# A change to a kernel

A Trainium2 kernel in raw Bass. Each change is traced through the code before it is run; then its result is given, and at the end why.

## The inputs

From the reference program:

~~~python
kernel_name = 'mk_perceiver_d2_seqx_r4_3bd6bf'
~~~

The reference program's inputs, by name, type and shape:

~~~text
x: float32 [1, 128, 256]
ctx_1024: float32 [1, 12544, 256]
mask_BxS2_bk0: bool [1, 12544]
L0_xattn_Wq: float32 [256, 1024]
L0_xattn_Wkv: float32 [256, 2048]
L0_xattn_Wo: float32 [1024, 256]
L0_xattn_bo: float32 [256]
L0_attn_alpha: float32 []
L0_attn_Wq: float32 [256, 256]
L0_attn_bq: float32 [256]
L0_attn_Wk: float32 [256, 256]
L0_attn_bk: float32 [256]
L0_attn_Wv: float32 [256, 256]
L0_attn_bv: float32 [256]
L0_attn_W_o: float32 [16, 16, 16]
L0_attn_Wfc: float32 [256, 256]
L0_attn_bfc: float32 [256]
L0_ffn_Wg: float32 [256, 8]
L0_ffn_bg: float32 [8]
L0_ffn_W1: float32 [8, 256, 512]
L0_ffn_b1: float32 [8, 512]
L0_ffn_W2: float32 [8, 512, 256]
L0_ffn_b2: float32 [8, 256]
L1_xattn_W: float32 [256, 256]
L1_xattn_b: float32 [256]
L1_attn_W_xproj: float32 [256, 96]
L1_attn_W_dt: float32 [64, 256]
L1_attn_b_dt: float32 [256]
L1_attn_A_log: float32 [256, 16]
L1_attn_D: float32 [256]
L1_ffn_gate_w: float32 [32, 256]
L1_ffn_gate_bias: float32 [32]
L1_ffn_expert_gate: float32 [32, 128, 256]
L1_ffn_expert_up: float32 [32, 128, 256]
L1_ffn_expert_down: float32 [32, 256, 128]
L1_ffn_shared_gate: float32 [256, 256]
L1_ffn_shared_up: float32 [256, 256]
L1_ffn_shared_down: float32 [256, 256]
~~~

## The kernel

This version passes the check below. Parts that the changes do not touch are left out, as marked.

~~~python
from contextlib import ExitStack
import concourse.bass as bass
from concourse import mybir
F32 = mybir.dt.float32
F32R = mybir.dt.float32r
BF16 = mybir.dt.bfloat16
I32 = mybir.dt.int32
U8 = mybir.dt.uint8
ALU = mybir.AluOpType
ACT = mybir.ActivationFunctionType
AX_X = mybir.AxisListType.X
P = 128
D = 256
KT = D // P
EPS = 1e-5
BIG = 1e30
NT = 7
CK = NT * P
HK = CK // 2
H0, DH0 = 16, 64
# ... lines 21 to 28 left out
def build(nc, t, out):
    with ExitStack() as top:
        def sb(name, shape, dt=F32, ctx=top):
            return ctx.enter_context(nc.sbuf_tensor(name, shape, dt))
        ps = top.enter_context(nc.psum_tensor("ps", [P, 8, 512], F32))
        named = {}
        def sem(name):
            if name not in named:
                named[name] = top.enter_context(nc.semaphore(name))
            return named[name]
# ... lines 39 to 44 left out
        def keep(name, shape, dt=F32):
            v[name] = sb(name, shape, dt)
            return v[name]
# ... lines 48 to 52 left out
        vare = keep("vare", [P, 1])
        minus_half = keep("minus_half", [P, 1])
        rstd = keep("rstd", [P, 1])
# ... lines 56 to 65 stand in the diff
        keep("zero", [P, 1])
        def norm_vector(dve, n):
            if n > 0:
# ... lines 69 to 73 left out
            nc.vector.tensor_scalar(xn[:, :], res[:, :], mv[:, 0:1], rstd[:, 0:1], ALU.subtract,
# ... lines 75 to 137 left out
    return ps[:, 0:2, :].rearrange("p b (m q) -> p (b m) q", q=P)
def stage_context(nc, t, sb, sem, link, ps, norms, v):
    norm_vector, norm_pool, norm_tensor = norms
# ... lines 141 to 149 stand in the diff
    PAIRS = H0 // 2
    V_AT = (0, 1, 2, 3, 4, 5, 7)
    v_steps = [u for u in range(steps - HG) if u % HG in V_AT]
    LG = 2 * KT
    later_at = [steps - 8, steps - 7, steps - 6, steps - 5, steps - 2, steps - 1]
    with ExitStack() as keep:
        U = sb("U", [P, H0, P], F32, keep)
        den = sb("den", [P, H0], F32, keep)
        rden = sb("rden", [P, H0], F32, keep)
        qh = sb("qh", [P, PAIRS, P], F32R, keep)
        ql = sb("ql", [P, PAIRS, P], F32R, keep)
        Kh = sb("Kh", [P, RING, CK], F32R, keep)
# ... lines 162 to 170 stand in the diff
        nmx = sb("nmx", [P, 1], F32, keep)
        al = sb("al", [P, 8], F32, keep)
        rs = sb("rs", [P, 8], F32, keep)
# ... lines 174 to 177 left out
        with ExitStack() as at_end:
            wo = sb("wo", [P, PAIRS, D], F32, at_end)
            oT = sb("oT", [P, PAIRS, P], F32, at_end)
        V0 = sb("V0", [P, NT, HG, P], F32R, keep)
        with ExitStack() as at_start:
            wq = sb("wq", [P, KT, W], F32, at_start)
            wk = sb("wk", [P, KT, W], F32, at_start)
# ... lines 185 to 197 stand in the diff
            return (p // 2) % RING, slice((p % 2) * HK, (p % 2 + 1) * HK)
        wx_first = Vraw[:, 0, :].rearrange("p (k n) -> p k n", k=KT)
        def v_high(g, i):
            return V[g % 2][:, i, :, 0:DH0]
        def v_low(g, i):
            return V[g % 2][:, i, :, DH0:P]
        def by_row(x):
            return x.rearrange("p t (s q) -> p s t q", s=2)
        def by_head(x):
            return x.rearrange("p (h c) -> p h c", c=DH0)
        with nc.Block() as block:
            @block.sync
            def _(sp):
                sp.dma_start(res[:, :], t["x"]).then_inc(sem("x_in"), 16)
                sp.dma_start(raw[:, :, :], t["ctxT"][0]).then_inc(sem("rawT_in"), 16)
# ... lines 213 to 220 left out
                sp.dma_start(v["bx"][:, :], t["bx"]).then_inc(sem("wx_early"), 16)
                sp.dma_start(v["brow"][:, :], t["brow"]).then_inc(sem("post_in"), 16)
                for c in range(1, chunks + 2):
# ... lines 224 to 237 stand in the diff
                    b = c % 2
                    pool.wait_ge(sem("rawT_in"), 16 * (c + 1))
                    if c >= 2:
                        pool.wait_ge(sem("piece_done"), H0 * (c - 1))
                    nc.gpsimd.tensor_copy(cTh[b][:, :, :], raw[:, :, :]).then_inc(sem("cT_split"), 1)
                    pool.wait_ge(sem("cT_split"), 2 * c + 1)
                    nc.gpsimd.tensor_tensor(cTl[b][:, :, :], raw[:, :, :], cTh[b][:, :, :].bitcast(F32),
                                            ALU.subtract).then_inc(sem("cT_split"), 1)
                def split_quarters(c):
                    b, quarter = c % 2, HK
                    pool.wait_ge(sem("rawT_in"), 16 * (c + 1))
                    pool.wait_ge(sem("piece_done"), H0 * (c - 1))
# ... lines 250 to 253 left out
                    ins.then_inc(sem("cT_split"), 1)
                    pool.wait_ge(sem("cT_split"), 2 * c + 1)
# ... lines 256 to 260 left out
                    ins.then_inc(sem("cT_split"), 1)
                def split_weight(w, high, low, arrived, split):
                    pool.wait_ge(sem(arrived), 32)
                    link(pool, nc.gpsimd.tensor_copy(high[:, :, right], w[:, :, right]), "pool_chain")
                    nc.gpsimd.tensor_tensor(low[:, :, right], w[:, :, right], high[:, :, right].bitcast(F32),
                                            ALU.subtract).then_inc(sem(split), 1)
                def split_values(j):
                    g, i = j // NT + 1, j % NT
                    pool.wait_ge(sem("vraw_ready"), j + 1)
                    if g == 1:
# ... lines 271 to 273 left out
                        pool.wait_ge(sem("wk_right"), 1)
                        pool.wait_ge(sem("wv_right"), 1)
                    else:
                        pool.wait_ge(sem("pv_done"), HG * (g - 1))
                    link(pool, nc.gpsimd.tensor_copy(v_high(g, i), by_head(Vraw[:, j % 2, :])), "pool_chain")
                    nc.gpsimd.tensor_tensor(v_low(g, i), by_head(Vraw[:, j % 2, :]), v_high(g, i).bitcast(F32),
                                            ALU.subtract).then_inc(sem("v_split"), 1)
                link(pool, nc.gpsimd.memset(v["zero"][:, :], 0.0), "pool_chain")
                link(pool, nc.gpsimd.memset(v["ident"][:, :], 0.0), "pool_chain")
                nc.gpsimd.affine_select(out=v["ident"][:, :], in_=v["ident"][:, :], compare_op=ALU.not_equal,
                                        fill=1.0, base=0, pattern=[[1, P]],
                                        channel_multiplier=-1).then_inc(sem("ident_ready"), 1)
# ... lines 286 to 288 left out
                split_weight(wk, wkh, wkl, "wk_in", "wk_right")
                pool.wait_ge(sem("wx_early"), 32)
                link(pool, nc.gpsimd.tensor_copy(v["d_wxh"][:, :, :], wx_first), "pool_chain")
                nc.gpsimd.tensor_tensor(v["d_wxl"][:, :, :], wx_first, v["d_wxh"][:, :, :].bitcast(F32),
                                        ALU.subtract).then_inc(sem("wx_split"), 1)
                split_context(1)
                link(pool, nc.gpsimd.memset(v["ones"][:, :], 1.0), "pool_chain")
                link(pool, nc.gpsimd.memset(v["hmask"][:, :], 1.0), "pool_chain")
                link(pool, nc.gpsimd.affine_select(out=v["hmask"][:, :], in_=v["hmask"][:, :], compare_op=ALU.is_ge,
                                                   fill=0.0, base=0, pattern=[[-DH1, HPT]],
# ... lines 299 to 313 stand in the diff
                nc.scalar.copy(cTh[0][:, :, :], raw[:, :, :]).then_inc(sem("cT_split"), 1)
                act.wait_ge(sem("wk_in"), 16)
                nc.scalar.copy(wkh[:, :, left], wk[:, :, left]).then_inc(sem("wk_left"), 1)
                act.wait_ge(sem("wv_in"), 16)
                nc.scalar.copy(wvh[:, :, left], wv[:, :, left]).then_inc(sem("wv_left"), 1)
                def high_parts(p):
                    act.wait_ge(sem("piece_done"), p + 1)
                    if p // 2 >= RING:
                        act.wait_ge(sem("scores_done"), p // 2 - RING + 1)
                    slot, cols = piece_of(p)
                    nc.scalar.copy(Kh[:, slot, cols], ps[:, piece_bank(p), 0:HK]).then_inc(sem("kh_ready"), 1)
                def exp_step(u):
                    par, h, b = (u // H0) % 2, u % H0, u % 8
                    act.wait_ge(sem("max_done"), u + 1)
                    if u >= 8:
# ... lines 329 to 335 stand in the diff
                    act.wait_ge(sem("wx_early"), 32)
                    m, cols = (G % LG) // 2, slice((G % 2) * HK, (G % 2 + 1) * HK)
                    nc.scalar.activation(v["d_kT"][G // LG][:, m, cols], ps[:, bank, 0:HK], ACT.Relu,
                                         bias=v["bx"][:, m:m + 1], scale=1.0).then_inc(sem("dkT_ready"), 1)
                for p in range(AHEAD):
                    high_parts(p)
                    if p == 1:
                        act.wait_ge(sem("q_done"), 1)
                        nc.scalar.activation(qh[:, :, :], q_ps(ps), ACT.Copy, scale=SCALE).then_inc(sem("qh_ready"), 1)
                for i in range(NT):
                    act.wait_ge(sem("v_done"), i + 1)
# ... lines 347 to 376 stand in the diff
            def _(dve):
                nc.vector.memset(U[:, :, :].rearrange("p h c -> p (h c)"), 0.0)
                nc.vector.memset(den[:, :], 0.0)
                link(dve, nc.vector.memset(nm[:, :, :].rearrange("p a h -> p (a h)"), BIG), "post_chain")
                dve.wait_ge(sem("x_in"), 16)
                norm_vector(dve, 0)
                def low_parts(p):
                    dve.wait_ge(sem("kh_ready"), p + 1)
                    slot, cols = piece_of(p)
                    nc.vector.tensor_tensor(Kl[:, slot, cols], ps[:, piece_bank(p), 0:HK], Kh[:, slot, cols].bitcast(F32),
                                            ALU.subtract).then_inc(sem("kl_ready"), 1)
                def max_step(u):
                    par, h = (u // H0) % 2, u % H0
                    dve.wait_ge(sem("max_done"), u)
                    dve.wait_ge(sem("scores_done"), u // 2 + 1)
                    nc.vector.tensor_reduce(nmx[:, :], S[u % 2], mybir.AxisListType.XY, ALU.max,
                                            negate=True).then_inc(sem("chunk_max"), 1)
                    dve.wait_ge(sem("chunk_max"), u + 1)
                    nc.vector.tensor_scalar(nm[:, par, h:h + 1], nmx[:, :], nm[:, 1 - par, h:h + 1], None,
# ... lines 396 to 408 stand in the diff
                    dve.wait_ge(sem("u_added"), steps - H0 + h + 2)
                    nc.vector.reciprocal(rden[:, h:h + 2], den[:, h:h + 2])
                    link(dve, nc.vector.tensor_tensor(U[:, h:h + 2, 0:DH0], U[:, h:h + 2, 0:DH0], U[:, h:h + 2, DH0:P],
                                                      ALU.add), "post_chain")
                    nc.vector.tensor_tensor(U[:, h, :].rearrange("p (s c) -> p s c", s=2), U[:, h:h + 2, 0:DH0],
                                            rden[:, h:h + 2].unsqueeze(2).broadcast_to([P, 2, DH0]),
                                            ALU.mult).then_inc(sem("U_scaled"), 1)
                dve.wait_ge(sem("cT_split"), 1)
                nc.vector.tensor_tensor(cTl[0][:, :, :], raw[:, :, :], cTh[0][:, :, :].bitcast(F32),
                                        ALU.subtract).then_inc(sem("cT_split"), 1)
                dve.wait_ge(sem("wk_left"), 1)
                nc.vector.tensor_tensor(wkl[:, :, left], wk[:, :, left], wkh[:, :, left].bitcast(F32),
                                        ALU.subtract).then_inc(sem("wk_left"), 1)
                dve.wait_ge(sem("wv_left"), 1)
                nc.vector.tensor_tensor(wvl[:, :, left], wv[:, :, left], wvh[:, :, left].bitcast(F32),
                                        ALU.subtract).then_inc(sem("wv_left"), 1)
                for p in range(AHEAD):
                    low_parts(p)
                    if p == 1:
                        dve.wait_ge(sem("qh_ready"), 1)
                        nc.vector.scalar_tensor_tensor(ql[:, :, :], q_ps(ps), SCALE, qh[:, :, :].bitcast(F32), ALU.mult,
                                                       ALU.subtract).then_inc(sem("ql_ready"), 1)
                for i in range(NT):
                    dve.wait_ge(sem("first_vh"), i + 1)
                    nc.vector.tensor_tensor(v_low(0, i), by_head(ps[:, first_bank(i), :]), v_high(0, i).bitcast(F32),
                                            ALU.subtract).then_inc(sem("first_vl"), 1)
# ... lines 435 to 467 stand in the diff
                nc.vector.tensor_tensor(res[:, :], res[:, :], ps[:, 0, 0:D], ALU.add).then_inc(sem("res_ready"), 1)
            @block.tensor
            def _(pe):
# ... lines 471 to 474 left out
                def project_q():
                    pe.wait_ge(sem("wq_in"), 16)
                    for m in range(PAIRS):
# ... lines 478 to 481 left out
                def piece(p):
                    c, m, half, n = p // H0, (p % H0) // 2, p % 2, 0
                    for w, x in ((wkh, cTh[c % 2]), (wkh, cTl[c % 2]), (wkl, cTh[c % 2])):
                        if p % H0 == 0 and n == KT:
                            pe.wait_ge(sem("cT_split"), 2 * c + 2)
                        if p == 0 and n == 2 * KT:
                            pe.wait_ge(sem("wk_left"), 2)
                        for k in range(KT):
                            mm = nc.tensor.matmul(ps[:, piece_bank(p), 0:HK], w[:, k, m * P:(m + 1) * P],
                                                  x[:, k, half * HK:(half + 1) * HK],
                                                  start=(n == 0), stop=(n == 3 * KT - 1))
                            n += 1
                    mm.then_inc(sem("piece_done"), 1)
                def values(g, i, bank):
                    c, n = g // 2, 0
                    cols = (left, right)[g % 2]
                    for x, w in ((cTh[c % 2], wvh), (cTl[c % 2], wvh), (cTh[c % 2], wvl)):
                        for k in range(KT):
                            mm = nc.tensor.matmul(ps[:, bank, :], x[:, k, i * P:(i + 1) * P], w[:, k, cols],
                                                  start=(n == 0), stop=(n == 3 * KT - 1))
                            n += 1
                    mm.then_inc(sem("v_done"), 1)
                def scores(pair):
                    m, slot = pair % PAIRS, pair % RING
                    for half in range(2):
                        keys, n = slice(half * HK, (half + 1) * HK), 0
                        for w, x in ((qh, Kh), (qh, Kl), (ql, Kh)):
                            for s in range(2):
                                mm = nc.tensor.matmul(S[s][:, half, :], w[halves[s], m, :], x[halves[s], slot, keys],
                                                      start=(n == 0), stop=(n == 2))
# ... lines 512 to 535 stand in the diff
                def later_keys(G, bank):
                    c = chunks + G // LG
                    if G == 0:
                        pe.wait_ge(sem("wx_split"), 1)
                    if G % LG == 0:
                        pe.wait_ge(sem("cT_split"), 2 * c + 2)
                    if 0 < G < len(later_at):
                        pe.wait_ge(sem("dkT_ready"), G)
                    relu_keys(nc, v, G % LG, cTh[c % 2], cTl[c % 2], ps[:, bank, 0:HK]).then_inc(sem("dk_done"), 1)
                def turn_heads(pairs, bank):
                    pe.wait_ge(sem("U_scaled"), pairs[-1] + 1)
                    for i, m in enumerate(pairs):
                        mm = nc.tensor.transpose(ps[:, bank, i * P:(i + 1) * P], U[:, 2 * m, :], ident[:, :])
                    mm.then_inc(sem("heads_turned"), 1)
                def project(pairs):
                    for m in pairs:
                        mm = nc.tensor.matmul(ps[:, 0, 0:D], oT[:, m, :], wo[:, m, :], start=False,
                                              stop=(m == PAIRS - 1))
                    return mm
                pe.wait_ge(sem("cT_split"), 1)
                pe.wait_ge(sem("wk_left"), 1)
                piece(0)
                piece(1)
                project_q()
                piece(2)
                piece(3)
# ... lines 562 to 567 stand in the diff
                        pe.wait_ge(sem("kl_ready"), i + 2)
                    else:
                        pe.wait_ge(sem("first_vl"), i - 1)
                    values(0, i, first_bank(i))
# ... lines 572 to 642 stand in the diff
                pe.wait_ge(sem("oT_ready"), 3)
                project((7,)).then_inc(sem("y0_done"), 1)
def stage_mix1(nc, t, sb, sem, link, ps, norms, v):
    norm_vector, norm_pool, norm_tensor = norms
    res, xnT = v["res"], v["xnT"]
# ... lines 648 to 651 left out
    with ExitStack() as own:
# ... lines 653 to 673 left out
        with nc.Block() as block:
# ... lines 675 to 745 left out
            def _(act):
                act.wait_ge(sem("logits1_done"), 1)
                nc.scalar.activation(sc[:, :], ps[:, 6, 0:E1], ACT.Exp, scale=-1.0).then_inc(sem("logits1_exp"), 1)
# ... lines 749 to 788 left out
def stage_scan(nc, t, sb, sem, link, ps, norms, v):
    norm_vector, norm_pool, norm_tensor = norms
    res, xn, xnT, ones, tri = v["res"], v["xn"], v["xnT"], v["ones"], v["tri"]
# ... lines 792 to 795 left out
    with ExitStack() as own:
# ... lines 797 to 819 left out
        with nc.Block() as block:
# ... lines 821 to 841 left out
            def _(act):
                act.wait_ge(sem("absz_ready"), 1)
                nc.scalar.activation(u[:, :], u[:, :], ACT.Exp, scale=-1.0).then_inc(sem("u_ready"), 1)
                act.wait_ge(sem("alog_in"), 16)
                nc.scalar.activation(ea[:, :], ea[:, :], ACT.Exp).then_inc(sem("ea_done"), 1)
# ... lines 847 to 851 left out
                for n in range(NB):
                    b = n % 2
                    act.wait_ge(sem("neg_ready"), n + 1)
                    nc.scalar.activation(inv[b][:, :], inv[b][:, :], ACT.Exp).then_inc(sem("inv_ready"), 1)
                    if n >= 2:
                        act.wait_ge(sem("y4_ready"), n - 1)
                    nc.scalar.activation(R[b][:, :], bank2(2 * b), ACT.Exp).then_inc(sem("R_ready"), 1)
            @block.vector
            def _(dve):
# ... lines 861 to 907 left out
                def outputs(n):
# ... lines 909 to 912 left out
                    nc.vector.tensor_reduce(y[:, n * BD:(n + 1) * BD], cn(la[n][:, :]), AX_X, ALU.add).then_inc(sem("y4_ready"), 1)
# ... lines 914 to 930 left out
            def _(pe):
# ... lines 932 to 959 left out
                def sums(n):
# ... lines 961 to 974 left out
def stage_relu_context(nc, t, sb, sem, link, ps, norms, v):
    norm_vector, norm_pool, norm_tensor = norms
    res, xnT, ident, wx, bx = v["res"], v["xnT"], v["ident"], v["wx"], v["bx"]
    chunks = t["ctxT"].shape[0]
# ... lines 979 to 990 left out
    with ExitStack() as own:
        raw, cTh, cTl, kT = v["d_raw"], v["d_cTh"], v["d_cTl"], v["d_kT"]
# ... lines 993 to 1003 left out
        prob = sb("d_prob", [P, 2, HK], F32, own)
# ... lines 1005 to 1009 left out
        nm = sb("d_nm", [P, 2], F32, own)
        nmx = sb("d_nmx", [P, 1], F32, own)
        al = sb("d_al", [P, 2], F32, own)
        rs = sb("d_rs", [P, 2], F32, own)
        S = ps[:, 2:4, 0:HK]
# ... lines 1015 to 1025 left out
        with nc.Block() as block:
            @block.sync
            def _(sp):
# ... lines 1029 to 1034 left out
                for C in range(4 + SKIP, chunks):
# ... lines 1036 to 1040 left out
                    sp.dma_start(raw[C % 2][:, :, :], t["ctxT"][C]).then_inc(sem(f"dctx_in{C % 2}"), 16)
# ... lines 1042 to 1044 left out
            def _(pool):
                def split_low(C):
                    pool.wait_ge(sem("dcTh_ready"), C + 1 - SKIP)
                    nc.gpsimd.tensor_tensor(cTl[C % 2][:, :, :], raw[C % 2][:, :, :], cTh[C % 2][:, :, :].bitcast(F32),
                                            ALU.subtract).then_inc(sem("dcTl_ready"), 1)
# ... lines 1050 to 1063 left out
            def _(act):
# ... lines 1065 to 1071 left out
                                         scale=1.0).then_inc(sem("dkT_ready"), 1)
# ... lines 1073 to 1080 left out
                def exp_step(c):
                    b = c % 2
                    act.wait_ge(sem("dmax_done"), c + 1)
                    act.wait_ge(sem("du_free"), max(c, 1))
                    nc.scalar.activation(al[:, b:b + 1], nm[:, 1 - b:2 - b], ACT.Exp, bias=nm[:, b:b + 1], scale=-1.0)
                    nc.scalar.activation(prob[:, :, :], Sm[:, :, :], ACT.Exp, bias=nm[:, b:b + 1], scale=1.0,
                                         accum_out=rs[:, b:b + 1]).then_inc(sem("dexp_done"), 1)
# ... lines 1088 to 1118 left out
                        dve.wait_ge(sem("dkT_ready"), KG * c + g + 1)
# ... lines 1120 to 1176 left out
            def _(pe):
                def turn_keys(c, n):
                    pe.wait_ge(sem("dkT_ready"), KG * (c + 1))
# ... lines 1180 to 1184 left out
                def scores(c):
                    halves = [slice(half * HK, (half + 1) * HK) for half in range(2)]
                    if c >= 1:
                        pe.wait_ge(sem("dmasked"), c)
                    for half, cols in enumerate(halves):
                        pe.wait_ge(sem("dkTh_ready"), KG * c + half + 3)
                        for q in (qh, ql):
                            for k in range(KT):
                                nc.tensor.matmul(S[:, half, :], q[:, k, :], kTh[:, k, cols],
                                                 start=(q is qh and k == 0), stop=False)
                    for half, cols in enumerate(halves):
                        pe.wait_ge(sem("dkTl_ready"), KG * c + half + 3)
                        for k in range(KT):
                            mm = nc.tensor.matmul(S[:, half, :], qh[:, k, :], kTl[:, k, cols], start=False,
                                                  stop=(k == KT - 1))
                    mm.then_inc(sem("ds_done"), 1)
                def weighted_sum(c):
                    b, n = c % 2, 0
                    pe.wait_ge(sem("du_free"), c + 1)
                    pe.wait_ge(sem("dkNl_ready"), NG * (c + 1))
                    pe.wait_ge(sem("dpTl_ready"), 2 * c + 2)
                    for p, x in ((pTh, kNh[b]), (pTh, kNl[b]), (pTl, kNh[b])):
                        for k in range(NT):
                            mm = nc.tensor.matmul(O, p[:, k * P:(k + 1) * P], x[:, k, :], start=(n == 0), stop=(n == 3 * NT - 1))
                            n += 1
                    mm.then_inc(sem("dpv_done"), 1)
                def keys(G):
                    C = G // KG
                    pe.wait_ge(sem("dkT_ready"), G - 1)
# ... lines 1214 to 1270 left out
def stage_mix0(nc, t, sb, sem, link, ps, norms, v):
    norm_vector, norm_pool, norm_tensor = norms
    res, xnT, ident = v["res"], v["xnT"], v["ident"]
    w1, w2, b1 = v["w1"], v["w2"], v["b1"]
    FT = F0 // P
    with ExitStack() as own:
# ... lines 1277 to 1287 left out
        with nc.Block() as block:
# ... lines 1289 to 1294 left out
            def _(pool):
# ... lines 1296 to 1299 left out
                nc.gpsimd.affine_select(out=v["below"][:, :, :], in_=v["below"][:, :, :], compare_op=ALU.is_gt,
                                        fill=0.0, base=0, pattern=[[1, E1], [-1, E1]],
                                        channel_multiplier=0).then_inc(sem("consts_ready"), 1)
# ... lines 1303 to 1318 left out
                dve.wait_ge(sem("consts_ready"), 2)
# ... lines 1320 to 1349 left out
            def _(act):
                def rectified(e):
# ... lines 1352 to 1354 left out
                    for f in range(FT):
                        ins = nc.scalar.activation(hT[e % 2][:, f, :], ps[:, e % 4, f * P:(f + 1) * P], ACT.Relu,
                                                   bias=b1[:, e * FT + f:e * FT + f + 1], scale=1.0)
# ... lines 1358 to 1402 left out
def stage_band(nc, t, sb, sem, link, ps, norms, v):
    norm_vector, norm_pool, norm_tensor = norms
    res, xnT, ident, ones, hmask = (v[n] for n in ("res", "xnT", "ident", "ones", "hmask"))
    SCALE = DH1 ** -0.5
    MAX_W, MIN_W = 120.0, 24.0
    with ExitStack() as own:
# ... lines 1409 to 1423 left out
        oT = sb("b_oT", [P, KT, P], F32, own)
# ... lines 1425 to 1460 left out
                dve.wait_ge(sem("consts_ready"), 1)
                dve.wait_ge(sem("band_in"), 96)
# ... lines 1463 to 1466 left out
                nc.vector.tensor_tensor(dist[:, :], v["disti"][:, 0, :], v["disti"][:, 1, :], ALU.max)
# ... lines 1468 to 1500 left out
                    nc.vector.tensor_tensor(wox[:, m, :, :], v["awo"][:, m, :].unsqueeze(1).broadcast_to([P, HPT, DH1]),
                                            hmask[:, :].unsqueeze(2).broadcast_to([P, HPT, DH1]),
                                            ALU.mult).then_inc(sem("wox_ready"), 1)
# ... lines 1504 to 1524 left out
                act.wait_ge(sem("band_in"), 96)
# ... lines 1526 to 1538 left out
                pe.wait_ge(sem("band_in"), 96)
# ... lines 1540 to 1549 left out
                nc.tensor.matmul(ps[:, 1, 0:D], ones[0:1, :], v["brow"][0:1, D:2 * D], start=True, stop=False)
                for k in range(KT):
                    mm = nc.tensor.matmul(ps[:, 1, 0:D], xnT[:, k, :], v["av"][:, k, :], start=False, stop=(k == KT - 1))
# ... lines 1553 to 1588 left out
                pe.wait_ge(sem("band_in"), 112)
                nc.tensor.matmul(ps[:, 1, 0:D], ones[0:1, :], v["brow"][0:1, 2 * D:3 * D], start=True, stop=False)
# ... lines 1591 to 1593 left out
def layout(inputs):
    import numpy as np
    a = {k: np.asarray(x) for k, x in inputs.items()}
    def rows(w):
# ... lines 1598 to 1644 left out
~~~

## The check

Each version is built for the chip and then run in the instruction-level simulator with its race detector on. The run must end, and the outputs must be finite and agree with the reference within bounds. A version can fail by a data race, a semaphore race, a deadlock, NaN or inf, wrong values, a read of memory that it has not written, or a refusal by the build. The simulator fills memory that was never written with NaN and refuses most reads of bytes that still belong to an earlier tile.

## Change 1, to the kernel above

~~~diff
--- before.py
+++ after.py
@@ -56,10 +56,12 @@
         ident = keep("ident", [P, P])
         keep("ones", [P, P])
         keep("hmask", [P, HPT])
-        keep("disti", [P, 2, P], I32)
+        raw = keep("raw", [P, KT, CK])
+        spread = raw[:, :, :].rearrange("p k n -> p (k n)")
+        v["disti"] = spread[:, 3 * KT * D:3 * KT * D + 2 * P].bitcast(I32).rearrange("p (a q) -> p a q", a=2)
         keep("brow", [1, 3 * D])
-        for name in ("aq", "ak", "av"):
-            keep(name, [P, KT, D])
+        for i, name in enumerate(("aq", "ak", "av")):
+            v[name] = spread[:, i * KT * D:(i + 1) * KT * D].rearrange("p (k n) -> p k n", k=KT)
         keep("awo", [P, KT, DH1])
         keep("abqk", [P, 2 * KT])
         keep("alpha", [P, 1])
@@ -141,9 +143,10 @@
     res, xnT, ident, ones = v["res"], v["xnT"], v["ident"], v["ones"]
     chunks = t["ctxT"].shape[0]
     steps = H0 * chunks
-    AHEAD = 4
+    AHEAD = 5
     RING = 2
     HG = 8
+    cycles = steps // 2
     SCALE = DH0 ** -0.5
     W = H0 * DH0
     WG = HG * DH0
@@ -162,9 +165,9 @@
         Kl = sb("Kl", [P, RING, CK], F32R, keep)
         cTh = [sb(f"cTh{i}", [P, KT, CK], F32R, keep) for i in range(2)]
         cTl = [sb(f"cTl{i}", [P, KT, CK], F32R, keep) for i in range(2)]
-        raw = sb("raw", [P, KT, CK], F32, keep)
+        raw = v["raw"]
         Vraw = sb("Vraw", [P, 2, WG], F32, keep)
-        prob = sb("prob", [P, 2, HK], F32, keep)
+        prob = [sb(f"prob{i}", [P, 2, HK], F32, keep) for i in range(2)]
         pT = [sb(f"pT{i}", [P, NT, 2, P], F32R, keep) for i in range(2)]
         osb = [v["xn"][:, i * P:(i + 1) * P] for i in range(2)]
         nm = sb("nm", [P, 2, H0], F32, keep)
@@ -185,13 +188,25 @@
             wv = sb("wv", [P, KT, W], F32, at_start)
         V = [V0, sb("V1", [P, NT, HG, P], F32R, keep)]
         S = [ps[:, 2 * i:2 * i + 2, 0:HK] for i in range(2)]
-        pT_ps = ps[:, 4:6, 0:HK].rearrange("p s (t q) -> p s t q", q=P // 2)
-        O_ps = ps[:, 4:6, HK:512]
-        OT_ps = ps[:, 6, 0:2 * P]
         halves = (slice(0, DH0), slice(DH0, P))
         left, right = slice(0, WG), slice(WG, W)
+        def banks(c):
+            return (4, 5) if c % 2 == 0 else (6, 7)
+        def turned_banks(u):
+            return banks(u // 2 + u % 2)
+        def turned(u):
+            first = turned_banks(u)[0]
+            return ps[:, first:first + 2, 0:HK].rearrange("p s (t q) -> p s t q", q=P // 2)
+        def value_bank(u):
+            return banks(u // 2)[0]
+        def sum_of(u):
+            bank = 5 if u == steps - 1 else banks(u // 2 + 1 - u % 2)[0]
+            return ps[:, bank, 0:2 * P]
+        def back_of(u):
+            odd = 1 if u >= steps - 2 else u % 2
+            return ps[:, 0:4, HK:512].rearrange("p (s a) n -> p a s n", a=2)[:, odd, :, :]
         def piece_bank(p):
-            return 4 + p % 4 if p < AHEAD else 7
+            return 4 + p % 4 if p < AHEAD else banks((p - AHEAD) // 2)[1]
         def first_bank(i):
             return (5, 6, 7, 6, 7, 6, 7)[i]
         def piece_of(p):
@@ -224,14 +239,16 @@
                     sp.wait_ge(sem("cT_split"), 2 * c)
                     sp.dma_start(raw[:, :, :], t["ctxT"][c % chunks]).then_inc(sem("rawT_in"), 16)
                     if c == 1:
-                        for name in ("aq", "ak", "av", "awo"):
-                            sp.dma_start(v[name][:, :, :], t[name]).then_inc(sem("band_in"), 16)
+                        sp.dma_start(v["awo"][:, :, :], t["awo"]).then_inc(sem("band_in"), 16)
                         sp.dma_start(v["abqk"][:, :], t["abqk"]).then_inc(sem("band_in"), 16)
                         sp.dma_start(v["alpha"][:, :], t["alpha"].partition_broadcast(P)).then_inc(sem("band_in"), 16)
                     if c == chunks:
                         sp.wait_ge(sem("pv_done"), steps - HG)
                         sp.wait_ge(sem("post_in"), 16)
                         sp.dma_start(wo[:, :, :], t["wo0"]).then_inc(sem("post_in"), 16)
+                sp.wait_ge(sem("cT_split"), 2 * (chunks + 2))
+                for name in ("aq", "ak", "av"):
+                    sp.dma_start(v[name], t[name]).then_inc(sem("band_in"), 16)
             @block.gpsimd
             def _(pool):
                 def split_context(c):
@@ -299,15 +316,16 @@
                                                    channel_multiplier=1), "pool_chain")
                 nc.gpsimd.affine_select(out=v["hmask"][:, :], in_=v["hmask"][:, :], compare_op=ALU.is_ge,
                                         fill=0.0, base=DH1 - 1, pattern=[[DH1, HPT]], channel_multiplier=-1)
-                nc.gpsimd.iota(v["disti"][:, 0, :], pattern=[[2, P]], base=0, channel_multiplier=-2)
-                nc.gpsimd.iota(v["disti"][:, 1, :], pattern=[[-2, P]], base=0,
-                               channel_multiplier=2).then_inc(sem("consts_ready"), 1)
                 for u in range(steps - HG):
                     if u in v_steps:
                         split_values(v_steps.index(u))
                     elif u % H0 == H0 - 2:
                         split_context(u // H0 + 2)
                 split_quarters(chunks + 1)
+                pool.wait_ge(sem("cT_split"), 2 * (chunks + 2))
+                nc.gpsimd.iota(v["disti"][:, 0, :], pattern=[[2, P]], base=0, channel_multiplier=-2)
+                nc.gpsimd.iota(v["disti"][:, 1, :], pattern=[[-2, P]], base=0,
+                               channel_multiplier=2).then_inc(sem("consts_ready"), 1)
             @block.scalar
             def _(act):
                 act.wait_ge(sem("rawT_in"), 16)
@@ -329,7 +347,7 @@
                         act.wait_ge(sem("u_added"), u - 7)
                     nc.scalar.activation(al[:, b:b + 1], nm[:, 1 - par, h:h + 1], ACT.Exp,
                                          bias=nm[:, par, h:h + 1], scale=-1.0)
-                    nc.scalar.activation(prob[:, :, :], S[u % 2], ACT.Exp, bias=nm[:, par, h:h + 1],
+                    nc.scalar.activation(prob[u % 2][:, :, :], S[u % 2], ACT.Exp, bias=nm[:, par, h:h + 1],
                                          scale=1.0, accum_out=rs[:, b:b + 1]).then_inc(sem("exp_done"), 1)
                 def later_keys(G, bank):
                     act.wait_ge(sem("dk_done"), G + 1)
@@ -347,30 +365,46 @@
                     nc.scalar.copy(v_high(0, i), by_head(ps[:, first_bank(i), :])).then_inc(sem("first_vh"), 1)
                     if i == 2:
                         exp_step(0)
-                for u in range(steps):
-                    act.wait_ge(sem("p_turned"), u + 1)
-                    nc.scalar.activation(by_row(pT[u % 2][:, :, 0, :]), pT_ps, ACT.Copy).then_inc(sem("pTh_ready"), 1)
-                    if u in v_steps:
-                        j = v_steps.index(u)
-                        act.wait_ge(sem("v_done"), NT + j + 1)
-                        if j == 0:
-                            act.wait_ge(sem("wx_split"), 1)
-                        if j >= 2:
-                            act.wait_ge(sem("v_split"), j - 1)
-                        nc.scalar.copy(Vraw[:, j % 2, :], ps[:, 6, :]).then_inc(sem("vraw_ready"), 1)
-                    if u in later_at:
-                        later_keys(later_at.index(u), 6)
-                    if u + 1 < steps:
-                        exp_step(u + 1)
-                    if u + AHEAD < steps:
-                        high_parts(u + AHEAD)
-                    if u == steps - 2:
-                        act.wait_ge(sem("heads_turned"), 1)
-                        nc.scalar.copy(oT[:, 0:4, :].rearrange("p m q -> p (m q)"), ps[:, 7, :]).then_inc(sem("oT_ready"), 1)
+                exp_step(1)
+                def copy_values(u):
+                    j = v_steps.index(u)
+                    act.wait_ge(sem("v_done"), NT + j + 1)
+                    if j == 0:
+                        act.wait_ge(sem("wx_split"), 1)
+                    if j >= 2:
+                        act.wait_ge(sem("v_split"), j - 1)
+                    nc.scalar.copy(Vraw[:, j % 2, :], ps[:, value_bank(u), :]).then_inc(sem("vraw_ready"), 1)
+                for c in range(cycles):
+                    e, o = 2 * c, 2 * c + 1
+                    act.wait_ge(sem("p_turned"), e + 1)
+                    for i, rows in enumerate(halves):
+                        nc.scalar.activation(pT[0][:, :, 0, rows], turned(e)[:, i, :, :],
+                                             ACT.Copy).then_inc(sem("pTh_ready"), 1)
+                    act.wait_ge(sem("p_turned"), o + 1)
+                    nc.scalar.activation(by_row(pT[1][:, :, 0, :]), turned(o), ACT.Copy).then_inc(sem("pTh_ready"), 1)
+                    if e in v_steps:
+                        copy_values(e)
+                    if e in later_at:
+                        later_keys(later_at.index(e), value_bank(e))
+                    if e + AHEAD < steps:
+                        high_parts(e + AHEAD)
+                    if e + 2 < steps:
+                        exp_step(e + 2)
+                    if o in v_steps:
+                        copy_values(o)
+                    if o in later_at:
+                        if c == cycles - 1:
+                            act.wait_ge(sem("heads_turned"), 1)
+                            nc.scalar.copy(oT[:, 0:4, :].rearrange("p m q -> p (m q)"), ps[:, 7, :]).then_inc(sem("oT_ready"), 1)
+                        later_keys(later_at.index(o), value_bank(o))
+                    if o + 2 < steps:
+                        exp_step(o + 2)
+                    if o + AHEAD < steps:
+                        high_parts(o + AHEAD)
                 later_keys(6, 2)
                 act.wait_ge(sem("heads_turned"), 2)
                 nc.scalar.copy(oT[:, 4:7, :].rearrange("p m q -> p (m q)"), ps[:, 7, 0:3 * P]).then_inc(sem("oT_ready"), 1)
-                later_keys(7, 3)
+                later_keys(7, 6)
                 act.wait_ge(sem("heads_turned"), 3)
                 nc.scalar.copy(oT[:, 7, :], ps[:, 4, 0:P]).then_inc(sem("oT_ready"), 1)
             @block.vector
@@ -396,13 +430,13 @@
                                             ALU.min).then_inc(sem("max_done"), 1)
                 def add_parts(u):
                     dve.wait_ge(sem("pv_done"), u + 1)
-                    nc.vector.tensor_reduce(osb[u % 2], OT_ps.rearrange("p (a q) -> p q a", a=2), AX_X,
+                    nc.vector.tensor_reduce(osb[u % 2], sum_of(u).rearrange("p (a q) -> p q a", a=2), AX_X,
                                             ALU.add).then_inc(sem("o_added"), 1)
                 def update_sums(u):
                     h, b = u % H0, u % 8
-                    dve.wait_ge(sem("p_turned"), u + 4)
+                    dve.wait_ge(sem("p_turned"), u + 4 - u % 2 if u < steps - 2 else u + 3)
                     sums = U[:, h, :].rearrange("p (s c) -> p s c", s=2)
-                    nc.vector.scalar_tensor_tensor(sums, sums, al[:, b:b + 1], O_ps,
+                    nc.vector.scalar_tensor_tensor(sums, sums, al[:, b:b + 1], back_of(u),
                                                    ALU.mult, ALU.add).then_inc(sem("u_added"), 1)
                 def scale_sums(m):
                     h = 2 * m
@@ -435,33 +469,41 @@
                     if i == 1:
                         max_step(0)
                 max_step(1)
-                for u in range(steps):
+                def add_denominator(u):
                     h, b = u % H0, u % 8
-                    if 1 <= u and u - 1 + AHEAD < steps:
-                        low_parts(u - 1 + AHEAD)
-                    dve.wait_ge(sem("pTh_ready"), u + 1)
-                    nc.vector.tensor_tensor(by_row(pT[u % 2][:, :, 1, :]), pT_ps,
-                                            by_row(pT[u % 2][:, :, 0, :]).bitcast(F32), ALU.subtract).then_inc(sem("pTl_ready"), 1)
-                    if u % 2 == 1 and u + 1 < steps:
-                        max_step(u + 1)
-                    if u >= 3:
-                        update_sums(u - 3)
-                    if u == steps - 1:
-                        update_sums(u - 2)
                     if u >= H0:
                         dve.wait_ge(sem("u_added"), u - H0 + 1)
                     nc.vector.tensor_scalar(den[:, h:h + 1], den[:, h:h + 1], al[:, b:b + 1],
                                             rs[:, b:b + 1], ALU.mult, ALU.add)
-                    if u % 2 == 1 and u + 2 < steps:
-                        max_step(u + 2)
-                    if u >= 1:
-                        add_parts(u - 1)
-                    if u >= steps - H0 + 4 and u % 2 == 0:
-                        scale_sums((u - (steps - H0) - 4) // 2)
-                    if u == steps - 1:
-                        scale_sums(PAIRS - 2)
+                for c in range(cycles):
+                    e, o = 2 * c, 2 * c + 1
+                    if c >= 1:
+                        add_parts(o - 2)
+                        if o - 2 + AHEAD < steps:
+                            low_parts(o - 2 + AHEAD)
+                    for i, rows in enumerate(halves):
+                        dve.wait_ge(sem("pTh_ready"), 3 * c + i + 1)
+                        nc.vector.tensor_tensor(pT[0][:, :, 1, rows], turned(e)[:, i, :, :],
+                                                pT[0][:, :, 0, rows].bitcast(F32), ALU.subtract).then_inc(sem("pTl_ready"), 1)
+                    add_denominator(e)
+                    if c >= 1:
+                        update_sums(e - 2)
+                        update_sums(o - 2)
+                    dve.wait_ge(sem("pTh_ready"), 3 * c + 3)
+                    nc.vector.tensor_tensor(by_row(pT[1][:, :, 1, :]), turned(o),
+                                            by_row(pT[1][:, :, 0, :]).bitcast(F32), ALU.subtract).then_inc(sem("pTl_ready"), 1)
+                    if e + 2 < steps:
+                        max_step(e + 2)
+                    if e + AHEAD < steps:
+                        low_parts(e + AHEAD)
+                    if o + 2 < steps:
+                        max_step(o + 2)
+                    add_denominator(o)
+                    add_parts(e)
+                    if o - 2 > steps - H0:
+                        scale_sums((o - 3 - (steps - H0)) // 2)
+                add_parts(steps - 1)
                 update_sums(steps - 2)
-                add_parts(steps - 1)
                 update_sums(steps - 1)
                 scale_sums(PAIRS - 1)
                 dve.wait_ge(sem("y0_done"), 1)
@@ -512,24 +554,20 @@
                             n += 1
                     mm.then_inc(sem("scores_done"), 1)
                 def turn_sums(u):
-                    if u >= steps - 3:
+                    if u >= steps - 2:
                         pe.wait_ge(sem("o_added"), u + 1)
                     for s, rows in enumerate(halves):
-                        mm = nc.tensor.transpose(O_ps[:, s, :], osb[u % 2][rows, :], ident[rows, rows])
+                        mm = nc.tensor.transpose(back_of(u)[:, s, :], osb[u % 2][rows, :], ident[rows, rows])
                     return mm
                 def weighted_sum(u):
                     h, g = u % H0, u // HG
-                    if u == steps - 1:
-                        pe.wait_ge(sem("pTl_ready"), u + 1)
-                    if u >= 1 and (u == steps - 1 or not (u + 1 in v_steps or u + 1 in later_at)):
-                        pe.wait_ge(sem("o_added"), u)
                     if h % HG == 0:
                         if g == 0:
                             pe.wait_ge(sem("first_vl"), NT)
                         else:
                             pe.wait_ge(sem("v_split"), NT * g)
                     for k in range(NT):
-                        mm = nc.tensor.matmul(OT_ps, V[g % 2][:, k, h % HG, :],
+                        mm = nc.tensor.matmul(sum_of(u), V[g % 2][:, k, h % HG, :],
                                               pT[u % 2][:, k, :, :].rearrange("p a q -> p (a q)"),
                                               start=(k == 0), stop=(k == NT - 1))
                     mm.then_inc(sem("pv_done"), 1)
@@ -562,6 +600,7 @@
                 pe.wait_ge(sem("ql_ready"), 1)
                 pe.wait_ge(sem("kl_ready"), 2)
                 scores(0)
+                piece(4)
                 pe.wait_ge(sem("wv_left"), 2)
                 for i in range(NT):
                     if i < 3:
@@ -572,71 +611,90 @@
                 pe.wait_ge(sem("kl_ready"), AHEAD)
                 pe.wait_ge(sem("first_vl"), 1)
                 pe.wait_ge(sem("wv_right"), 1)
-                for u in range(steps):
-                    h, g = u % H0, u // HG
-                    pe.wait_ge(sem("exp_done"), u + 1)
-                    if u >= 4:
-                        pe.wait_ge(sem("u_added"), u - 3)
-                    elif u >= 1:
-                        pe.wait_ge(sem("pTl_ready"), u)
+                def turn(u):
                     for k in range(NT):
-                        for s, rows in enumerate(halves):
-                            mm = nc.tensor.transpose(pT_ps[:, s, k, :],
-                                                     prob[:, :, :].rearrange("p a n -> p (a n)")[rows, k * P:(k + 1) * P],
+                        for i, rows in enumerate(halves):
+                            mm = nc.tensor.transpose(turned(u)[:, i, k, :],
+                                                     prob[u % 2][:, :, :].rearrange("p a n -> p (a n)")[rows, k * P:(k + 1) * P],
                                                      ident[rows, rows])
-                    if u >= 3:
-                        mm = turn_sums(u - 3)
+                    if u >= 2 and u % 2 == 1:
+                        turn_sums(u - 3)
+                        mm = turn_sums(u - 2)
                     mm.then_inc(sem("p_turned"), 1)
-                    if u % 2 == 1 and u + 1 < steps:
-                        scores((u + 1) // 2)
-                    if u in v_steps:
-                        j = v_steps.index(u)
-                        gn, i = g + 1, V_AT.index(u % HG)
-                        if j == 0:
-                            pe.wait_ge(sem("first_vl"), NT)
-                        if u >= 2:
-                            pe.wait_ge(sem("o_added"), u - 1)
-                        if gn % 2 == 0 and i == 0:
-                            pe.wait_ge(sem("cT_split"), gn + 2)
-                        values(gn, i, 6)
-                    if u in later_at:
-                        pe.wait_ge(sem("o_added"), u - 1)
-                        pe.wait_ge(sem("vraw_ready"), len(v_steps))
-                        later_keys(later_at.index(u), 6)
-                    p = u + AHEAD
-                    if p < steps:
-                        if p == AHEAD:
-                            pe.wait_ge(sem("first_vl"), NT)
-                        pe.wait_ge(sem("kl_ready"), p)
-                        if p == H0 // 2:
-                            pe.wait_ge(sem("wk_right"), 1)
-                        piece(p)
-                    if u >= 1:
-                        if u in v_steps:
-                            pe.wait_ge(sem("vraw_ready"), v_steps.index(u) + 1)
-                        if u in later_at:
-                            pe.wait_ge(sem("dkT_ready"), later_at.index(u) + 1)
-                        if u == steps - 1:
-                            pe.wait_ge(sem("u_added"), u - 2)
-                            turn_sums(u - 2).then_inc(sem("p_turned"), 1)
-                        weighted_sum(u - 1)
-                    if u == steps - 1:
-                        pe.wait_ge(sem("consts_ready"), 1)
-                        pe.wait_ge(sem("post_in"), 32)
-                        nc.tensor.matmul(ps[:, 0, 0:D], ones[0:1, :], v["brow"][0:1, 0:D], start=True, stop=False)
-                        pe.wait_ge(sem("oT_ready"), 1)
-                        project(range(0, 4))
-                        later_keys(6, 2)
-                    if u == steps - 3:
+                def next_values(u):
+                    j, gn, i = v_steps.index(u), u // HG + 1, V_AT.index(u % HG)
+                    if gn % 2 == 0 and i == 0:
+                        pe.wait_ge(sem("cT_split"), gn + 2)
+                    values(gn, i, value_bank(u))
+                def next_piece(p):
+                    if p == H0 // 2:
+                        pe.wait_ge(sem("wk_right"), 1)
+                    piece(p)
+                for c in range(cycles):
+                    e, o = 2 * c, 2 * c + 1
+                    pe.wait_ge(sem("exp_done"), e + 1)
+                    if c >= 1:
+                        pe.wait_ge(sem("o_added"), e - 1)
+                    turn(e)
+                    pe.wait_ge(sem("exp_done"), o + 1)
+                    if c + 1 < cycles:
+                        scores(c + 1)
+                    if c == 0:
+                        pe.wait_ge(sem("first_vl"), NT)
+                    elif o - 2 + AHEAD < steps:
+                        pe.wait_ge(sem("kl_ready"), o - 2 + AHEAD + 1)
+                    else:
                         pe.wait_ge(sem("kl_ready"), steps)
-                        turn_heads((0, 1, 2, 3), 7)
+                        pe.wait_ge(sem("o_added"), o - 1)
+                    turn(o)
+                    if c == cycles - 1:
+                        break
+                    if e in v_steps:
+                        pe.wait_ge(sem("pTl_ready"), 3 * c + 1)
+                        next_values(e)
+                    if e in later_at:
+                        pe.wait_ge(sem("pTl_ready"), 3 * c + 1)
+                        later_keys(later_at.index(e), value_bank(e))
+                    if e + AHEAD < steps:
+                        pe.wait_ge(sem("pTl_ready"), 3 * c + 2)
+                        next_piece(e + AHEAD)
+                    pe.wait_ge(sem("pTl_ready"), 3 * c + 3)
+                    weighted_sum(e)
+                    if o in v_steps:
+                        if e in v_steps:
+                            pe.wait_ge(sem("vraw_ready"), v_steps.index(e) + 1)
+                        next_values(o)
+                    if o in later_at:
+                        later_keys(later_at.index(o), value_bank(o))
+                    if o + AHEAD < steps:
+                        pe.wait_ge(sem("kl_ready"), o + AHEAD)
+                        next_piece(o + AHEAD)
+                    if o in v_steps:
+                        pe.wait_ge(sem("vraw_ready"), v_steps.index(o) + 1)
+                    if o in later_at:
+                        pe.wait_ge(sem("dkT_ready"), later_at.index(o) + 1)
+                    weighted_sum(o)
+                pe.wait_ge(sem("pTl_ready"), 3 * cycles - 2)
+                later_keys(4, value_bank(steps - 2))
+                pe.wait_ge(sem("pTl_ready"), 3 * cycles - 1)
+                turn_heads((0, 1, 2, 3), 7)
+                pe.wait_ge(sem("pTl_ready"), 3 * cycles)
+                weighted_sum(steps - 2)
+                weighted_sum(steps - 1)
+                later_keys(5, value_bank(steps - 1))
                 pe.wait_ge(sem("u_added"), steps - 2)
                 turn_sums(steps - 2).then_inc(sem("p_turned"), 1)
-                weighted_sum(steps - 1)
+                pe.wait_ge(sem("consts_ready"), 1)
+                pe.wait_ge(sem("post_in"), 32)
+                nc.tensor.matmul(ps[:, 0, 0:D], ones[0:1, :], v["brow"][0:1, 0:D], start=True, stop=False)
+                pe.wait_ge(sem("oT_ready"), 1)
+                project(range(0, 4))
+                later_keys(6, 2)
                 turn_heads((4, 5, 6), 7)
-                later_keys(7, 3)
                 pe.wait_ge(sem("u_added"), steps - 1)
                 turn_sums(steps - 1).then_inc(sem("p_turned"), 1)
+                pe.wait_ge(sem("dkT_ready"), 6)
+                later_keys(7, 6)
                 pe.wait_ge(sem("oT_ready"), 2)
                 project(range(4, 7))
                 turn_heads((7,), 4)
~~~

### Trace

1. Hunks in order.
 - Top: `raw` becomes a kernel-long tile. `aq/ak/av` are views at elements 0..1535 of its flat row (2*896=1792), `disti` at 1536..1791.
 - Context constants: AHEAD 4→5, `cycles = steps // 2`, `prob` doubled.
 - PSUM map: `banks(c)` is (4,5) or (6,7); `back_of` sits in columns 448..511 of banks 0-3; `piece_bank`, `value_bank` and `sum_of` follow.
 - SP: the `aq/ak/av` loads move after the last `cT_split`. Pool: `iota` moves likewise.
 - ACT, DVE, PE: loops rewritten by cycle of two heads. `pTh_ready` and `pTl_ready` count 3 per cycle. Tail rewritten.

2. Does space grow past the limit? `prob` gains 2*448*4 = 3584 B. The views remove 3*2048+1024 = 7168 B from the early pool, while `raw` only moves (7168 B). In the context stage the net is about -3.6 KB. In later stages `raw` stays (7168) in place of 7168 removed. The sum is unchanged, so space closes.

3. Views: `spread[:, 1536:1792]` is 256 elements, bitcast to I32 and split a=2: [P,2,128]. `v["aq"]` is [P,2,256], the former shape. Later uses such as `v["av"][:, k, :]` index an AP, and `v["disti"][:, 0, :]` likewise. SP issues `dma_start(v[name], t[name])` with matching shapes. The rewrite is legal.

4. Who still reads `raw` when the views are written? The raw loads run c=1..chunks+1, so `cT_split` ends at 2*(chunks+2). Each split adds 2, including chunk 0 (ACT one, DVE one). SP waits for that total, so all reads of `raw` are done. Pool waits for the same value before `iota` and increments `consts_ready`. DMA and iota bytes are disjoint. `band_in` totals: awo, abqk, alpha give 48, plus three = 96, then the 112 wait as before. Stage_band's waits on 96 need all six, apart from a seventh whose line is left out. PE's tail needs `consts_ready` 1 for `ones`; iota waits only on the splits, so there is no cycle if the splits finish.

5. Split progress: `split_context(u//H0+2)` waits `piece_done >= H0*(c-1)`. Pieces for chunk c-1 need cT of that chunk. That chain is unchanged in kind, with one more piece ahead. `split_quarters(chunks+1)` waits `piece_done` H0*chunks, i.e. all pieces.

6. PSUM banks at startup. AHEAD=5: pieces 0-4 use banks 4,5,6,7,4. Piece 4 rewrites bank 4 after piece 0 was read: PE has waited `kl_ready` 2, so ACT's high and DVE's low of 0 and 1 are done. q_ps occupies banks 0,1 and `scores(0)` waits `ql_ready`. First values: banks (5,6,7,6,7,6,7), with waits `kl_ready` i+2 for i<3: 2,3,4. Bank 5 (piece 1) needs kl 2, bank 6 (piece 2) needs kl 3, bank 7 needs kl 4. For i=3, `first_vl` 2 frees bank 6 (i=1). All close. After the loop PE waits `kl_ready` AHEAD=5.

7. Slot and order at startup: high_parts(4) has slot (4//2)%2 = 0 and p//2 = 2 >= RING, so ACT waits `scores_done` 1. `scores(0)` precedes piece 4 on PE, so no cycle. low_parts(4) waits `kh_ready` 5. The write of Kl slot 0 follows that same `scores_done` through `kh_ready`.

8. Cycle 0 on PE: `exp_done` 1, turn(0) on turned_banks(0)=banks(0)=(4,5). Bank 4 held piece 4 (kl 5 done). Bank 5 held first value 0: `first_vl` 1 waited. Then `exp_done` 2. ACT issues exp_step(1) after the NT copies; it needs `max_done` 2, and DVE's max_step(1) sits after the first_vl loop and needs `scores_done` 1. Fine. `scores(1)` writes S[0], S[1] in banks 0-3 after both exps; DVE's maxes preceded the exps. It needs Kh/Kl slot 1, i.e. pieces 2,3: kl 5 waited. turn(1): banks(1)=(6,7), after `first_vl` NT. No `turn_sums`, since u=1 is below 2.

9. ACT cycle 0: reads turned(0) in two halves, bank 4 then bank 5 (3*0+1, +2), then turned(1) whole: `pTh_ready` 3. DVE waits 1, 2, 3. PE: u=0 in v_steps; `pTl_ready` 1 frees bank 4; `values(1,0,4)`. next_piece(5) to banks(0)[1]=5 after `pTl_ready` 2. Then `pTl_ready` 3, weighted_sum(0) into sum_of(0)=banks(1)[0]=6: turned(1) is consumed. u=1: waits `vraw_ready` 1, values into value_bank(1)=4. piece(6) → banks((6-5)//2=0)[1]=5, with `kl_ready` 6, so piece 5 is evacuated. weighted_sum(1) → sum_of(1)=banks(0)[0]=4 after `vraw_ready` 2. Every bank reuse is ordered.

10. Is there a deadlock around kl 6? ACT cycle 0: copy_values(0), high_parts(5), exp_step(2), copy_values(1), exp_step(3), high_parts(6). high_parts(5): slot 0, `scores_done` 1, fine. exp_step(2) needs `max_done` 3. DVE cycle 0: two lows, den(0), odd low, max_step(2) needing `scores_done` 2 (issued), low_parts(5), max_step(3), den(1), add_parts(0). low_parts(5) needs `kh_ready` 6. PE meanwhile goes values(1), waits kl 6, piece 6. No cycle. high_parts(6): 6//2=3 needs `scores_done` 2, already issued.

11. Cycle 1 on PE: `exp_done` 3, `o_added` >= 1 (e-1=1). turn(2): banks(1)=(6,7). Bank 6 held sum 0, freed by `o_added` 1. Bank 7 held turned(1), read by `pTl_ready` 3. `exp_done` 4, scores(2) into banks 0-3: Kh slot 0, pieces 4,5. PE waited kl 6. Then `kl_ready` o-2+AHEAD+1 = 3-2+5+1 = 7: piece 6 evacuated from bank 5. turn(3): banks(2)=(4,5). Bank 4 held sum_of(1), which needs `o_added` 2. DVE order: add_parts(1) is issued before low_parts(6), so `kl_ready` 7 implies add_parts(1) issued earlier. VectorE is strict FIFO, so the bank-4 read precedes. For the detector, a later increment on the in-order queue carries the earlier read, as the other reuses here also rely on it. The odd low needs both halves of the chain: ACT's high_parts(6) is done before low_parts(6).

12. `turn_sums` in turn(3): turn_sums(0) and turn_sums(1) write `back_of` in columns 448..511 of banks 0-3 and read osb 0, 1; `o_added` 2 follows from step 11. Question: do these writes collide with engines reading S in the same banks? scores(2) has just been written; max_step(4) waits `scores_done` 3, which scores(2) raises before turn(3). DVE's max_step(e+2=4) is issued after the wait `pTh_ready` 3c+3=6, hence after `p_turned` 4, which follows turn_sums. ACT's exp(4) follows max. So no reader is in those banks. The `start` flags: a transpose clears the bank's bits only, and S groups there are closed. `back_of(0)`: rearrange "(s a)", s=2, a=2, odd=0 → banks 0,2; odd=1 → banks 1,3. DVE's update_sums(0): `p_turned` u+4-u%2 = 4; update_sums(1): 1+4-1 = 4. Both right.

13. The update reads banks 0-3; the next writer is scores(c+1) at cycle 2, after `exp_done` 6. exp(5) waits max_done 6; DVE issues max_step(5) of cycle 1 after update_sums(0), (1). Closed by FIFO. ACT's exp(4) reading S[0] against DVE's update in bank 0: update_sums(0) precedes max_step(4) on DVE, so exp follows. But update_sums(0) versus ACT exp(3) reading S[1]: exp_done 4 precedes scores(2). And max_step(5) reads banks 2,3 while exp(4) reads 0,1. Disjoint.

14. Bank 4/5 conflict between ACT and DVE on different data: in cycle 0 ACT's copy of turned(0)[1] is bank 5 while DVE reads bank 4. ACT copy_values(0) on bank 4 waits `v_done`, behind `pTl_ready` 1. ACT high_parts(5) bank 5 waits piece_done behind `pTl_ready` 2. PE's weighted_sum(1) on bank 4 against DVE low_parts in bank 5: separate. The partition halves in `pT[0][:, :, 0, rows]` index the free axis, with `turned(e)[:, i]` shape [P,7,64]: matches.

15. `al` slots: exp_step(u) for u>=8 waits `u_added` u-7. exp_step(8) is in cycle 3 (e+2=8), needing `u_added` 1: update_sums(0) in cycle 1. `rs` slot: add_denominator(0) precedes update_sums(0) on DVE. exp_step(9): `u_added` 2; den(1) earlier. `prob[u%2]`: exp(2) overwrites prob[0] after turn(0): max_done 3 needs scores(1), which PE queued after turn(0), in program order. exp(3) overwrites prob[1] before turn(1)? max_step(2) waits behind `pTh_ready` 3, thus after turn(1). Closed.

16. pT reuse: ACT writes pT[0] at cycle 1 after `p_turned` 3, which comes after weighted_sum(0) in PE order. DVE's odd read of it is past. Good. osb: add_parts(2) overwrites osb[0] at the end of cycle 1, after `p_turned` 4 was met by update_sums, hence turn_sums(0) done.

17. V ordering: weighted_sum at h%8=0 for g>=1 waits `v_split` 7g. Value steps at u%8 in 0..5,7; u=7's copy precedes cycle 4's weighted_sum(8). Pool `split_values(j)` for g≥2 waits `pv_done` 8(g-1): at u=8 the values go to Vraw, split after pv_done 8, already queued. Last value in u=7 copied in ACT's cycle 3; `vraw_ready` waited. For u with e not in v_steps (u%8=6), o=7: value_bank(7)=banks(3)[0]=6, last turned(6)[0], `pTl_ready` 3c+3 covers it.

18. `split_context(c)` is at u%16=14, with values gn even i=0 waiting `cT_split` gn+2: at u=8, gn=2: 4, chunk 1's split done early. At u=24, gn=4, needs 6: chunk 2 split at u=14, needing piece_done 16: reached at p=15, u=10. piece(32) at u=27 also. wvh cols left/right are present. cT[0] overwritten by chunk 2 must follow values(1,..) reads: v_steps 0..7 issue values g=1; split at list position 14 follows splits of u≤13, including the first seven j. Good.

19. later_at = steps-8,-7,-6,-5,-2,-1. Cycle of steps-8 (e, o): later_keys(0) in value_bank(e) after `pTl_ready`; o's later_keys(1) waits `dkT_ready` 1. `dkT_ready` 2 before weighted_sum(o) (o's sum bank = value bank). Order OK. G=4 at steps-2 is after the break: e bank needs `pTl_ready` 3*cycles-2; it waits `dkT_ready` 4 and `cT_split` 2*(chunks+1)+2 — the last quarters, which need all pieces (last p at u=steps-6, before). `kl_ready` steps was waited. No cycle: SP's last raw load needs `cT_split` 2*(chunks+1), done earlier.

20. Tail banks, steps=16*chunks, cycles-1 odd: banks(e)=(6,7), turned(o)=(4,5). later_keys(4) → bank 6 after half 0. turn_heads → bank 7 after half 1; `U_scaled` 4. DVE scale_sums at cycle c: o-2 > steps-16, index (o-3-(steps-16))//2: o=steps-13 gives 0, o=steps-1 gives 6. Index 0 waits `u_added` steps-14: update of head 1 occurs in the cycle with o-2 = steps-15, the same cycle, before. Index 3 occurs at o=steps-7; fine. weighted_sum(steps-2) → sum_of = banks(cycles)[0] = 4; weighted_sum(steps-1) → bank 5. later_keys(5) → bank 6, waiting `dkT_ready` 5.

21. ACT at the last cycle: later_keys(4, 6), then heads copy, later_keys(5, 6). `oT` to ACT precedes dk 5's copy; PE needs neither in reverse. turn_sums(steps-2) waits `u_added` steps-2, `o_added` steps-1, writes odd=1: banks 1,3. DVE: add_parts(steps-2) ends the loop, scale_sums(6), add_parts(steps-1), update_sums(steps-2) with `p_turned` u+3 = steps+1: steps turns plus one. Good. bank 0 projection while DVE reads banks 1,3: separate. later_keys(6) → bank 2, while turn_sums(steps-1) writes 1,3 after `u_added` steps-1. update_sums(steps-1): `p_turned` steps+2. Question: does wo's group in bank 0 lose bits? No other matmul touches bank 0 until project ends. turn_heads((4,5,6),7) must follow ACT's read of bank 7: `oT_ready` 1 waited. later_keys(7, 6) waits `dkT_ready` 6 (G=5 in bank 6 read); later_keys skips its own wait because len(later_at)=6. turn_heads((7,),4): bank 4 sum read by add_parts(steps-2) long before `U_scaled` 8.

22. ACT tail: later_keys(6, 2), heads 2, later_keys(7, 6), heads 3. PE waits `oT_ready` 2, 3 consistently. ACT reading bank 2 for G=6 while DVE or PE use 1,3: separate. `wo` sits in `at_end` memory aliasing wq/wk; its DMA waits are unchanged.

23. One more place: in the last cycle DVE's U reading for `scale_sums` uses SBUF only. For cycles with o-2+AHEAD >= steps only the last qualifies (o+3 >= steps: o=steps-3 and steps-1), so both take the `else`; `o_added` o-1 is add_parts(o-2). Closed.

24. Weighing: the riskiest new access is `back_of` sharing banks 0-3 with S; `p_turned` 4 ahead of max_step and the FIFO order of update_sums before max_step close it. Counts of 3 per cycle match on all engines, and no wait lacks a producer. Remaining risk lies in lines left out (the stages reading `aq/ak/av`). The forecast is a pass.

Verdict before the run: it passes the check (chance of passing: 77 in 100).

### Result

The version failed with a semaphore race.

~~~text
SemaphoreRace: Activation (I-17970) waits for semaphore $108 band_in >= 96, which can be met by SP (I-101) (incremented it to 64), SP (I-102) (incremented it to 80), SP (I-103) (incremented it to 96) and also by SP (I-102) (incremented it to 80), SP (I-103) (incremented it to 96), SP (I-17863) (incremented it to 112): on hardware the wait may pass after either.
~~~

## Trying a fix

Activation (I-17970) waits for `band_in` >= 96. With `awo`, `abqk` and `alpha` at 48, SP's I-101, I-102 and I-103 are the moved loads of `aq`, `ak` and `av`: 64, 80, 96. I-17863 is a seventh load, to 112, on a left-out line, likely in `stage_band`. Nothing makes SP await the three before issuing it, so its 16 can stand in for one of theirs. Formerly all six loads preceded further `raw` loads whose arrival was awaited, which likely ordered them; the change put three behind the last `raw` load. A repair must order the seventh increment after the counted six. An SP wait for 96 after the moved loads does so, and covers the DVE, ACT and PE waits for 96 together.

~~~diff
--- before.py
+++ after.py
@@ -250,4 +250,5 @@
                 for name in ("aq", "ak", "av"):
                     sp.dma_start(v[name], t[name]).then_inc(sem("band_in"), 16)
+                sp.wait_ge(sem("band_in"), 96)
             @block.gpsimd
             def _(pool):
~~~

Six increments of 16 give 96, so SP's wait has its producers, and all six are issued before it. I-17863 comes later in SP's program and can no longer add to an unfinished count. The loads depend only on `cT_split`, so no cycle appears, and no space or count changes. The remaining risk is a second fault in `stage_band` or a later stage, hidden until now, such as one around the views into `raw`. Chance of passing: 87 in 100.

The patched version passed the check.

The pass confirms that the SP wait for 96 closes the reported race and that no further fault was hidden behind it in this check; the patched version was not run on a chip. It cures the fault. The try's "must" is too strong: an order after the three waits for 96 would also have served. The patch gives up overlap: SP's later loads cannot be issued while the three are in flight. A separate semaphore for the seventh load would keep that overlap, but its line is left out, and placing it in `stage_band` is a guess.

## Why change 1 failed

A wait for at least a count names a number, not the loads that supply it. A further load's increment is harmless only when it is ordered after the wait, or after the increments that the wait counted. Before the change the later raw loads on SP's queue, and the `cT_split` waits that depended on them, likely gave that order; this was not run.

The Trainium skill's DMA page states the same hazard: with two DMAs in flight on one semaphore, a wait can pass on the later one's early increments. So a chip could read `aq`, `ak` or `av` before they land; how often was not run.

The trace in hindsight. Step 4 reached the semaphore and stopped: "Stage_band's waits on 96 need all six, apart from a seventh whose line is left out." It added up the total but did not ask whether the seventh could stand in for one of the six. Printed `pe.wait_ge(sem("band_in"), 112)` beside three waits on 96 shows a further 16 on the same count. Step 24's "no wait lacks a producer" checked only for too few increments, not for too many.

Step 5's sentence on chunk c-1 is true but is not about the pieces that its wait counts: `piece_done >= H0*(c-1)` covers the pieces through chunk c-2, the last user of that buffer. Step 23 says "only the last qualifies" and then counts two cycles, `o = steps-3` and `o = steps-1`; two is right. Step 22 is wrong that `wo` aliases `wq`/`wk`: `at_end` closes just before `V0` is allocated, so by the order of the lines `wo` and `oT` share `V0`'s bytes, which fits SP's wait on `pv_done` before the `wo` load; `wq` and `wk` are released before `V1`. Step 16's "odd read" of `pT[0]` is the even one, since the odd subtract reads `pT[1]`. None of these slips bears on the fault.

To carry over. When DMA loads that share a semaphore move later on their queue, list every increment of that semaphore and check that every increment which an intermediate wait does not count is ordered after that wait or after the increments that it counts, including what the old place's later waits had ordered.
